# A change to a kernel

A Trainium2 kernel in raw Bass. Each change is traced through the code before it is run; then its result is given, and at the end why.

## The inputs

From the reference program:

~~~python
kernel_name = 'mk_gnn_preln_d1_gnn_r64_4a9130'
~~~

The reference program's inputs, by name, type and shape:

~~~text
x: float32 [50000, 256]
src: int32 [12500]
dst: int32 [12500]
edge_type_2: int32 [12500]
edge_weight: float32 [12500]
L0_gnn_W_src: float32 [256, 256]
L0_gnn_W_dst: float32 [256, 256]
L0_gnn_att_src: float32 [2, 8, 32]
L0_gnn_att_dst: float32 [2, 8, 32]
L0_gnn_bias: float32 [256]
L0_gnn_ln1_g: float32 [256]
L0_gnn_ln1_b: float32 [256]
L0_gnn_ln2_g: float32 [256]
L0_gnn_ln2_b: float32 [256]
L0_gnn_ffn_W1: float32 [1024, 256]
L0_gnn_ffn_b1: float32 [1024]
L0_gnn_ffn_W2: float32 [256, 1024]
L0_gnn_ffn_b2: float32 [256]
~~~

## The kernel

This version passes the check below. Parts that the changes do not touch are left out, as marked.

~~~python
from contextlib import ExitStack
import numpy as np
import concourse.bass as bass
from concourse import mybir
F32 = mybir.dt.float32
F32R = mybir.dt.float32r
I32 = mybir.dt.int32
ALU = mybir.AluOpType
ACT = mybir.ActivationFunctionType
AX = mybir.AxisListType.X
P = 128
TG = 4
GR = TG * P
HEADS = 8
BLOCKS = P // HEADS
EPS = 1e-5
BIG = 1e30
class Step:
    def __init__(self, k, off, turn=2):
        self.k, self.off, self.turn = k, off, turn
    def __add__(self, d):
        return Step(self.k, self.off + d, self.turn)
    def __sub__(self, d):
        return Step(self.k, self.off - d, self.turn)
    @property
    def n(self):
        return self.turn * self.k + self.off
    def before(self, bufs):
        return (self.turn // bufs) * self.k + self.off // bufs
    @property
    def half(self):
        return self.before(2)
    @property
    def par(self):
        return self.off % 2
    def exists(self, count):
        return not isinstance(self.n, int) or 0 <= self.n < count
def chunks(j):
    return [Step(j.k, 2 * j.off + q, 2 * j.turn) for q in range(2)]
def wait_count(eng, sem, count):
    if not (isinstance(count, int) and count <= 0):
        eng.wait_ge(sem, count)
AB = 4
LAG = 2
XB = 4
RB = 4
MB = 4
SB = 20
SBN = 6
RO = 4
ENDS_KEPT = 4
SPLITS = 9
NB = 4
TURN_AT = (1, 8)
PLACE_AT = range(4, 49, 3)
RSTD_AT = (len(PLACE_AT) + 8, len(PLACE_AT) + 18, len(PLACE_AT) + 58)
STATS2_AT = 12
RELU2_AT = 26
def steps(eng, body, first, last, lo, hi, turn=2):
    for s in range(first, lo):
        body(Step(0, s, turn))
    if hi > lo:
        with eng.Fori(lo // turn, hi // turn) as k:
            for s in range(turn):
                body(Step(k, s, turn))
    for s in range(max(lo, hi), last):
        body(Step(0, s, turn))
def build(nc, x, ends_cols, next_cols, type_cols, weight_cols, dst_line, w_src_t, w_dst_t,
          att_src, att_dst, bias, g1, b1, g2, b2, g1_cols, b1_cols, w1_t, ffn_b1_cols, w2_t, ffn_b2, out):
    NROWS, D = x.shape
    NT = NROWS // P
    NG = NT // TG
    NCH = next_cols.shape[1]
    EP = NCH * P
    BW = EP // BLOCKS
    NPAIR = NCH // 2
    C = D // HEADS
    KC = D // P
    F = w1_t.shape[1]
    MF = F // P
    SC = 2 * HEADS
    WV = D + 2 * SC
    EMPTY = EP
    SQ = 32
    QS = P // SQ
    NQ = GR // SQ
    assert D == KC * P and NT % TG == 0 and NCH % 2 == 0 and NCH < P and EP % BLOCKS == 0 and NPAIR > max(RELU2_AT, PLACE_AT[-1]) and NCH > RSTD_AT[2] and D == 2 * P and QS * KC * SQ == D
    sums = nc.dram_tensor("sums", (EP + P, D), F32, kind="Internal").ap()
    row_of = [nc.dram_tensor(f"row_of_{i}", (NROWS + P, 1), I32, kind="Internal").ap() for i in range(RB)]
    msgs = nc.dram_tensor("msgs", (EP, D), F32, kind="Internal").ap()
    line = nc.dram_tensor("line", (EP + 2, 1), I32, kind="Internal").ap()
    s_src = nc.dram_tensor("s_src", (EP, 1), I32, kind="Internal").ap()
    s_type = nc.dram_tensor("s_type", (EP, 1), I32, kind="Internal").ap()
    s_weight = nc.dram_tensor("s_weight", (EP, 1), I32, kind="Internal").ap()
    h_rows = [nc.dram_tensor(f"h_rows_{i}", (GR, D), F32, kind="Internal").ap() for i in range(2)]
    z_rows = [nc.dram_tensor(f"z_rows_{i}", (GR, D), F32, kind="Internal").ap() for i in range(2)]
# ... lines 97 to 99 left out
    with ExitStack() as ctx:
        def sb(name, shape, dt=F32):
            return ctx.enter_context(nc.sbuf_tensor(name, shape, dt))
        def sem(name):
            return ctx.enter_context(nc.semaphore(name))
# ... lines 105 to 129 left out
        ARENA = 23552
        arena = sb("arena", [P, ARENA])
        used = [0]
        def part(dims, dt=None):
            n = int(np.prod(dims))
            a = arena[:, used[0]:used[0] + n]
            used[0] += n
            assert used[0] <= ARENA
            if dt is not None:
                a = a.bitcast(dt)
            if len(dims) == 2:
                a = a.rearrange("p (a b) -> p a b", a=dims[0])
            if len(dims) == 3:
                a = a.rearrange("p (a b c) -> p a b c", a=dims[0], b=dims[1])
            return a
# ... lines 145 to 163 left out
        starts_here, whole, fin_keep, gin_keep = (part([NCH]) for _ in range(4))
# ... lines 165 to 181 left out
        prob = part([2 * HEADS, P])
        rec_out = arena[:, records_at:records_at + 2 * RO * D].rearrange("p (a b) -> p a b", a=2 * RO)
        assert 2 * RO * D <= 2 * HEADS * P
        fix_ends = prob[:, 0:4, :].rearrange("p (a h) e -> p a (h e)", a=2)
        fix_rec = prob[:, 4:6, :].rearrange("p h e -> p (h e)")
# ... lines 187 to 195 left out
        used[0] = edges_end
        all_dst, all_num = part([EP], I32), part([BW], I32)
        w1, w2, w_lift = part([KC, F]), part([MF, D]), part([KC, D])
        cmp_a = xb[:, 0, :, :].rearrange("p t d -> p (t d)")[:, 0:BW]
# ... lines 200 to 219 left out
        def pb(name):
            return ctx.enter_context(nc.psum_tensor(name, [P, 2, 512], F32))
        ps_t, ps_x, ps_f, ps_a = pb("ps_t"), pb("ps_x"), pb("ps_f"), pb("ps_a")
        (weights_in, rows_in, cols_in, consts, setup_step, hidden_in, hidden_pe, hidden_made, proj_hi_ready, weights_split, line_in,
# ... lines 224 to 226 left out
         scan_step, ends_ready, ends_turned, carry_ready, carry_turned, diff_ready, exp_ready, sums_ready, sums_carried, coef_ready, coef_turned, coef_out,
         vals_ready, line_turned, distance_made, eq_ready, agg_done, rec_made, fix_in, fix_step, fix_pe, fix_made, fix_stored, target_ready, target_step, node_rows_set,
         sp_gate, pool_gate, dve_gate, node_rows_in,
         n_stats, n_prepared, n_pow, n_scaled, nh_ready, nt_turned, nt_hi, nt_lo, lifted,
# ... lines 231 to 238 left out
         scan_step ends_ready ends_turned carry_ready carry_turned diff_ready exp_ready sums_ready sums_carried coef_ready coef_turned coef_out
         vals_ready line_turned distance_made eq_ready agg_done rec_made fix_in fix_step fix_pe fix_made fix_stored target_ready target_step node_rows_set
         sp_gate pool_gate dve_gate node_rows_in
         n_stats n_prepared n_pow n_scaled nh_ready nt_turned nt_hi nt_lo lifted
# ... lines 243 to 246 left out
        def sem_pair(name):
            return [sem(f"{name}_{i}") for i in range(2)]
        rec_in, stored = (sem_pair(n) for n in ("rec_in", "stored"))
        msg_stored = [sem(f"msg_stored_{i}") for i in range(MB)]
        agg_stored = [sem(f"agg_stored_{i}") for i in range(RO)]
        x_in = [sem(f"x_in_{i}") for i in range(NB)]
        rows_stored = [sem(f"rows_stored_{i}") for i in range(RB)]
        gathered = [sem(f"gathered_{i}") for i in range(XB)]
        msg_loaded = [sem(f"msg_loaded_{i}") for i in range(SB // 2)]
        def wide(a, dims):
            return a.to_broadcast(dims)
        def records_stored(eng):
            for i in range(RO):
                eng.wait_ge(agg_stored[i], 16 * ((NPAIR + RO - 1 - i) // RO))
        def loaded(j):
            b = j.off % SB
            return msg_soon[:, 2 * b:2 * b + 2, :] if b < SBN else msg_late[:, 2 * (b - SBN):2 * (b - SBN) + 2, :]
        def load_ends(eng, c):
            to = 2 * (NPAIR - ENDS_KEPT)
            eng.dma_start(fix_ends[c:to:2, :, :], sums[0:EP].rearrange("(j p c) d -> c j p d", p=P, c=2)[c][0:NPAIR - ENDS_KEPT, 0:P:P - 1, :]).then_inc(fix_in, 16)
        def by_quarter(a):
            return a.rearrange("p (q b f) -> p q b f", q=QS, b=KC)
        def by_half(a):
            return a.rearrange("p (b q f) -> p q b f", q=QS, b=KC)
        def acc(i):
            return ps_a if i.par == 0 else ps_t
        def node_buf(g):
            return (g.off + NPAIR) % NB
        def front_stats(eng, f):
            wait_count(eng, x_stats, TG * f.n)
            for t in range(TG):
                eng.bn_stats(stat[:, t, :], xb[:, f.off % XB, t, :]).then_inc(stat_step, 1)
            eng.wait_ge(stat_step, TG * f.n + TG)
            eng.sem_inc(dve_gate, 1)
            for t in range(TG):
                eng.bn_aggr(mv[:, f.off % 4, t, :], stat[:, t, :]).then_inc(x_stats, 1)
        def front_slots(q):
            return min(2, NPAIR - 2 * q), slice(2 * (q % 2), 2 * (q % 2) + min(2, NPAIR - 2 * q))
        def front_root(eng, q):
            pairs, at = front_slots(q)
            eng.wait_ge(x_stats, TG * (2 * q + pairs))
            eng.activation(root[:, at, :], mv[:, at, :, 1], ACT.Sqrt, bias=eps[:, :], scale=1.0).then_inc(x_root, 1)
# ... lines 289 to 305 left out
        def front_relu(eng, f):
            eng.wait_ge(x_scaled, f.n // 2 + 1)
            wait_count(eng, xt_turned, KC * (f.n - 1))
            for t in range(TG):
                eng.activation(h[:, f.par, t, :], xb[:, f.off % XB, t, :], ACT.Relu,
                               bias=shift[:, f.off % 4, t:t + 1], scale=rstd[:, f.off % 4, t:t + 1]).then_inc(h_ready, 1)
        def front_turn(eng, f):
            eng.wait_ge(h_ready, TG * f.n + TG)
            wait_count(eng, xt_lo, KC * f.n)
            for k in range(KC):
                for t in range(TG):
                    ins = eng.transpose(ps_t[:, k, t * P:(t + 1) * P], h[:, f.par, t, k * P:(k + 1) * P],
                                        ident[:, :])
                ins.then_inc(xt_turned, 1)
        def front_hi(eng, f):
            wait_count(eng, xs_done, TG * (f.n - 1))
            for k in range(KC):
                eng.wait_ge(xt_turned, KC * f.n + k + 1)
                eng.copy(zt[0][:, f.par, k, :], ps_t[:, k, :]).then_inc(xt_hi, 1)
        def front_lo(eng, f):
            wait_count(eng, xs_done, TG * (f.n - 1))
            for k in range(KC):
                eng.wait_ge(xt_hi, KC * f.n + k + 1)
                eng.tensor_tensor(zt[1][:, f.par, k, :], ps_t[:, k, :], zt[0][:, f.par, k, :].bitcast(F32),
                                  ALU.subtract).then_inc(xt_lo, 1)
# ... lines 331 to 347 left out
        PAIR_LOOP = (NPAIR, NPAIR, XB)
        SUM_LOOP = (NPAIR, NPAIR, SB)
        NODE_LOOP = (NG, NG, 4)
        block = ctx.enter_context(nc.Block())
        @block.sync
        def _(sp):
# ... lines 354 to 358 left out
            def quarter(q):
                return slice(SQ * q, SQ * q + SQ)
            def rows_of(a, q):
                return a.rearrange("(q b f) n -> q f b n", q=QS, b=KC)[q]
            def cols_of(a, q):
                return a.rearrange("o (q b f) -> q f (b o)", q=QS, b=KC)[q]
# ... lines 365 to 367 left out
            sp.dma_start(hidden_bias[:, :], ffn_b1_cols).then_inc(hidden_in, 16)
            sp.dma_start(w2, w2_t.rearrange("(m p) n -> p m n", p=P)).then_inc(rows_in, 16)
            for q in range(QS):
                sp.dma_start(w_lift[quarter(q)], rows_of(w_src_t, q)).then_inc(rows_in, 16)
                sp.dma_start(g1_col[quarter(q)], cols_of(g1, q), allow_slow_non_contiguous=True).then_inc(rows_in, 16)
            for n, a in enumerate((bias, g1, b1, g2, b2, ffn_b2)):
                sp.dma_start(rows[:, n, :], a.to_broadcast([P, D])).then_inc(rows_in, 16)
            sp.wait_ge(line_in, 16)
            sp.wait_ge(in_order, 1)
            sp.dma_start(line_ch[0:NCH, :], bass.AP(line.tensor, 0, [[P, NCH], [1, P + 2]])).then_inc(line_ch_in, 16)
            sp.wait_ge(empty_set, 1)
            sp.wait_ge(rows_in, 16 * (7 + 2 * QS))
            sp.dma_start(sums[EMPTY:EMPTY + P, :], rows[:, 0, :]).then_inc(empty_stored, 16)
            for i in range(RB):
                sp.dma_start(row_of[i][0:NROWS, :].rearrange("(p t) o -> p (t o)", p=P), node_rows[:, :]).then_inc(rows_cleared, 16)
            def load_nodes(g):
                b = node_buf(g)
                if g.n < NB:
                    sp.wait_ge(h_ready, TG * (NPAIR - NB + g.n + 1))
                wait_count(sp, nh_ready, TG * (g.n - NB + 1))
                sp.sem_inc(sp_gate, 1)
                wait_count(sp, x_res_ready, g.n - NB + 1)
                sp.dma_start(xb[:, b, :, :], x_tiles[:, bass.ds(TG * g.n, TG), :]).then_inc(x_in[b], 16)
            def pair(j):
                if not j.exists(NPAIR):
                    return
                sp.wait_ge(msg_made, 2 * j.n + 2)
                sp.dma_start(msgs.rearrange("(j p c) d -> j p c d", p=P, c=2)[j.n],
                             msg_out[:, j.off % MB, :, :]).then_inc(msg_stored[j.off % MB], 16)
                g = j.n - (NPAIR - NB - 2)
                if 0 <= g < NB:
                    load_nodes(Step(0, g, 4))
            steps(sp, pair, 0, NPAIR, *PAIR_LOOP)
            def load_pair(j):
                if not j.exists(NPAIR):
                    return
                b = j.off % SB
                if j.n < SBN:
                    sp.wait_ge(msg_stored[j.n % MB], 16 * (j.n // MB + 1))
                if j.n == SBN:
                    sp.wait_ge(alpha_ready, 1)
                    for i in range(MB):
                        sp.wait_ge(msg_stored[i], 16 * ((NPAIR + MB - 1 - i) // MB))
                wait_count(sp, agg_done, j.n + 1 - SB)
                sp.dma_start(loaded(j), msgs.rearrange("(j p c) d -> j p c d", p=P, c=2)[j.n]).then_inc(msg_loaded[b // 2], 16)
            def sum_pair(j):
                load_pair(j + SB - 1)
                if not j.exists(NPAIR):
                    return
                b = 2 * (j.off % RO)
                if j.n == NPAIR - 1:
                    for k in range(NPAIR - ENDS_KEPT - RO, NPAIR - ENDS_KEPT):
                        sp.wait_ge(agg_stored[k % RO], 16 * (k // RO + 1))
                    for c in range(2):
                        load_ends(sp, c)
                sp.wait_ge(rec_made, j.n + 1)
                if j.n >= NPAIR - ENDS_KEPT:
                    for c in range(2):
                        sp.dma_start(fix_ends[2 * j.n + c:2 * j.n + c + 1, :, :], rec_out[0:P:P - 1, b + c, :]).then_inc(fix_in, 16)
                sp.dma_start(sums[0:EP].rearrange("(j p c) d -> j p c d", p=P, c=2)[j.n],
                             rec_out[:, b:b + 2, :]).then_inc(agg_stored[j.off % RO], 16)
            steps(sp, sum_pair, 1 - SB, NPAIR, *SUM_LOOP)
            def quarters(n, tile, rows_n, stored_n, landed, turned, to):
                wait_count(sp, landed, 64 * (n - 1))
                sp.dma_start(rows_n[n % 2].rearrange("(t p) d -> p t d", p=P), tile).then_inc(stored_n, 16)
                sp.wait_ge(stored_n, 16 * (n + 1))
                wait_count(sp, turned, n)
                for q in range(QS):
                    sp.dma_start(to[SQ * q:SQ * q + SQ, :, :], rows_n[n % 2].rearrange("(j n) (q e) -> q n j e", n=SQ, q=QS)[q]).then_inc(landed, 16)
            def nodes(i):
                g, o, n, b = i + 4, i - 1, i + 1, i + 3
                if g.exists(NG) and g.n >= NB:
                    load_nodes(g)
                if n.exists(NG) and n.n >= 1:
                    sp.wait_ge(z_ready, n.n + 1)
                    quarters(n.n - 1, z, z_rows, z_stored, z_quarters, z_turned, zq)
                if b.exists(NG):
                    sp.wait_ge(nh_ready, TG * b.n + TG)
                    quarters(b.n - 2, h[:, b.par, :, :], h_rows, h_stored, h_quarters, h_turned, hq)
                if o.exists(NG):
                    sp.wait_ge(out_ready, o.n + 1)
                    sp.dma_start(out_tiles[:, bass.ds(TG * o.n, TG), :], ob[:, o.par, :, :]).then_inc(stored[o.par], 16)
            steps(sp, nodes, -1, NG + 1, *NODE_LOOP)
            sp.wait_ge(stored[0], 16 * ((NG + 1) // 2))
            if NG > 1:
                sp.wait_ge(stored[1], 16 * (NG // 2))
        @block.gpsimd
        def _(pool):
            pool.memset(ident[:, :], 0.0).then_inc(consts, 1)
            pool.memset(ones[:, :], 1.0).then_inc(consts, 1)
            pool.memset(eps[:, :], EPS).then_inc(consts, 1)
            pool.memset(minus_half[:, :], -0.5).then_inc(consts, 1)
            pool.memset(node_rows[:, :], EMPTY).then_inc(empty_set, 1)
            pool.iota(target_i, pattern=[[P, NCH]], base=0, channel_multiplier=1).then_inc(consts, 1)
            pool.iota(place_i.rearrange("p (j c) -> p j c", c=2), pattern=[[2 * P, NPAIR], [1, 2]], base=0, channel_multiplier=2).then_inc(consts, 1)
            pool.iota(chunk_i[:, 0:1], pattern=[[1, 1]], base=0, channel_multiplier=1).then_inc(consts, 1)
            pool.iota(chunk_i[:, 1:2], pattern=[[1, 1]], base=EP + 1, channel_multiplier=1).then_inc(consts, 1)
            pool.memset(bounds, 1.0).then_inc(consts, 1)
            pool.iota(flag_i, pattern=[[1, 1]], base=NROWS, channel_multiplier=1).then_inc(consts, 1)
            pool.wait_ge(consts, 10)
            pool.affine_select(out=ident[:, :], in_=ident[:, :], compare_op=ALU.not_equal, fill=1.0, base=0,
                               pattern=[[-1, P]], channel_multiplier=1).then_inc(consts, 1)
            pool.affine_select(out=upper, in_=bounds[:, 0, :], compare_op=ALU.is_gt, fill=0.0, base=0,
                               pattern=[[1, NCH]], channel_multiplier=-1).then_inc(consts, 1)
            pool.affine_select(out=lower, in_=bounds[:, 1, :], compare_op=ALU.is_gt, fill=0.0, base=0,
                               pattern=[[-1, NCH]], channel_multiplier=1).then_inc(consts, 1)
            pool.wait_ge(flag_done, 1)
            pool.wait_ge(line_in, 16)
            pool.wait_ge(cols_in, 16 * 4)
            disorder = pool.value_load(flag_i[0:1, 0:1], min_val=0, max_val=EP)
            with pool.If(disorder > 0):
                pool.wait_ge(weights_split, 2 * KC)
                pool.dma_start(all_dst, line_row[0:1, 1:EP + 1].to_broadcast([P, EP])).then_inc(all_in, 16)
                pool.iota(all_num, pattern=[[1, BW]], base=0, channel_multiplier=0).then_inc(num_ready, 1)
                pool.wait_ge(ranked, 2)
                pool.wait_ge(all_in, 16)
                pool.wait_ge(num_ready, 1)
                with pool.Fori(0, NCH) as c:
                    for n, a in enumerate((rank_i, rank1_i, src_i, dst_i, type_i, ew.bitcast(I32))):
                        pool.tensor_copy(moved[:, n:n + 1], a[:, bass.ds(c, 1)]).then_inc(moved_copied, 1)
                    pool.wait_ge(moved_copied, 6 * c + 6)
                    pool.sem_inc(pool_gate, 1)
                    for to, at, n in ((s_src, 0, 2), (line, 1, 3), (s_type, 0, 4), (s_weight, 0, 5)):
                        pool.indirect_dma_start(to, bass.IndirectOffsetOnAxis(ap=moved[:, at:at + 1], axis=0),
                                                moved[:, n:n + 1], None).then_inc(sorted_out, 16)
                    pool.wait_ge(sorted_out, 64 * c + 64)
                    pool.sem_inc(pool_gate, 1)
                for to, of in ((src_i, s_src), (dst_i, line[1:EP + 1]), (next_i, line[2:EP + 2]), (type_i, s_type),
                               (ew.bitcast(I32), s_weight)):
                    pool.dma_start(to, of.rearrange("(c p) o -> p (c o)", p=P), allow_slow_non_contiguous=True).then_inc(sorted_in, 16)
                pool.wait_ge(sorted_in, 16 * 5)
            pool.memset(flag_f, 0.0).then_inc(in_order, 1)
            def gather(j):
                if not j.exists(NPAIR):
                    return
                b = j.off % XB
                for t in range(TG):
                    wait_count(pool, h_ready, TG * (j.n - XB) + t + 1)
                    at = edge_ends[:, 2 * j.n + t % 2, 1 - t // 2:2 - t // 2]
                    pool.indirect_dma_start(xb[:, b, t, :], None, x,
                                            bass.IndirectOffsetOnAxis(ap=at, axis=0)).then_inc(gathered[b], 16)
            def place(c):
                if c.n in RSTD_AT:
                    input_rstd(Step(0, RSTD_AT.index(c.n), 4))
                b = c.off % RB
                wait_count(pool, rows_stored[b], 16 * c.before(RB))
                pool.sem_inc(pool_gate, 1)
                pool.indirect_dma_start(row_of[b], bass.IndirectOffsetOnAxis(ap=records[:, c.n, 0:1], axis=0),
                                        records[:, c.n, 1:2], None).then_inc(rows_stored[b], 16)
            def input_rstd(g):
                pool.wait_ge(n_prepared, 2 * g.n + 2)
                wait_count(pool, nh_ready, TG * (g.n - 1))
                pool.tensor_tensor(n_rstd[:, g.par, :], n_var[:, g.par, :], minus_half[:, 0:TG], ALU.pow).then_inc(n_pow, 1)
                pool.wait_ge(n_pow, g.n + 1)
                pool.tensor_tensor(n_shift[:, g.par, :], n_mm[:, g.par, :], n_rstd[:, g.par, :], ALU.mult).then_inc(n_scaled, 1)
            def pair(j):
                gather(j)
                if j.n == PLACE_AT[0]:
                    pool.wait_ge(target_ready, 1)
                    pool.wait_ge(rows_cleared, 16 * RB)
                if j.n in PLACE_AT:
                    place(Step(0, PLACE_AT.index(j.n), NCH))
            pool.wait_ge(in_order, 1)
            steps(pool, pair, 0, NPAIR, *PAIR_LOOP)
            steps(pool, place, len(PLACE_AT), NCH, NCH, NCH, RB)
            for i in range(RB):
                pool.wait_ge(rows_stored[i], 16 * ((NCH + RB - 1 - i) // RB))
            pool.wait_ge(rec_made, 1)
            for to, of in zip([node_rows[:, :]] + [other_rows[:, i, :] for i in range(RB - 1)], row_of):
                pool.dma_start(to, of[0:NROWS, :].rearrange("(p t) o -> p (t o)", p=P)).then_inc(node_rows_in, 16)
            def gather_records(g):
                wait_count(pool, rec_in[g.par], 64 * g.half)
                wait_count(pool, y_made, 2 * (g.n - 1))
                pool.sem_inc(pool_gate, 1)
                for t in range(TG):
                    at = node_rows[:, TG * g.n + t:TG * g.n + t + 1]
                    pool.indirect_dma_start(rec[:, g.par, t, :], None, sums,
                                            bass.IndirectOffsetOnAxis(ap=at, axis=0)).then_inc(rec_in[g.par], 16)
            def first_rstd(n):
                pool.wait_ge(y_prepared, 2 * n.n + 2)
                wait_count(pool, z_ready, n.n)
                pool.tensor_tensor(y_rstd, y_var, minus_half[:, 0:TG], ALU.pow).then_inc(y_pow, 1)
                pool.wait_ge(y_pow, n.n + 1)
                pool.tensor_tensor(y_shift, y_mm, y_rstd, ALU.mult).then_inc(y_scaled, 1)
            def second_rstd(o):
                pool.wait_ge(u_prepared, o.n + 1)
                pool.tensor_tensor(u_rstd, u_var, minus_half[:, 0:TG], ALU.pow).then_inc(u_scaled, 1)
            def input_residual(n):
                b = node_buf(n)
                pool.wait_ge(x_in[b], 16 * (n.before(NB) + 1))
                wait_count(pool, out_ready, n.n - NB + 1)
                pool.tensor_tensor(x_res[:, n.off % NB], xb[:, b, :, :], wide(rows[:, 4:5, :], [P, TG, D]), ALU.add).then_inc(x_res_ready, 1)
            def first_residual(n):
                pool.wait_ge(z_ready, n.n + 1)
                wait_count(pool, u_ready, 2 * (n.n - 1))
                if n.n == 0:
                    for t in range(TG):
                        ins = pool.tensor_tensor(by_quarter(res[:, n.par, t, :]), by_half(z[:, t, :]), by_quarter(rows[:, 1, :]), ALU.mult)
                    ins.then_inc(res_part, 1)
                else:
                    pool.tensor_tensor(res[:, n.par], z, wide(rows[:, 1:2, :], [P, TG, D]), ALU.mult).then_inc(res_part, 1)
                pool.wait_ge(res_part, n.n + 1)
                pool.tensor_tensor(res[:, n.par], res[:, n.par], wide(rows[:, 2:3, :], [P, TG, D]), ALU.add).then_inc(res_ready, 1)
            def input_lo(a):
                pool.wait_ge(nt_hi, KC * a.n + KC)
                pool.tensor_tensor(xt[1][:, :, :], h_t, xt[0][:, :, :].bitcast(F32), ALU.subtract).then_inc(nt_lo, KC)
            def z_rest(n):
                pool.wait_ge(zt_hi, KC * n.n + KC)
                pool.tensor_tensor(zt[1][:, n.par, :, :], z_t, zt[0][:, n.par, :, :].bitcast(F32), ALU.subtract).then_inc(zt_lo, KC)
            def nodes(i):
# ... lines 578 to 597 left out
                if n.n > 1 and n.exists(NG):
                    z_rest(n)
            input_residual(Step(0, 0, 4))
            pool.wait_ge(fix_made, 1)
            records_stored(pool)
            pool.wait_ge(empty_stored, 16)
            pool.wait_ge(masks_made, 1)
            pool.indirect_dma_start(sums, bass.IndirectOffsetOnAxis(ap=fix_pos[0:NCH, :], axis=0), fix_rec[0:NCH, :], None).then_inc(fix_stored, 16)
            input_residual(Step(0, 1, 4))
            pool.wait_ge(node_rows_set, RB - 1)
            pool.wait_ge(fix_stored, 16)
            for g in range(2):
                gather_records(Step(0, g, 4))
            steps(pool, nodes, -1, NG + 1, *NODE_LOOP)
        @block.scalar
        def _(act):
# ... lines 614 to 624 left out
            def ffn_hi():
                act.wait_ge(setup_step, 16 + KC + 1 + D // SQ)
                for k in range(KC):
                    act.copy(lift[0][:, k, :], w_lift[:, k, :]).then_inc(proj_hi_ready, 1)
                for k in range(KC):
                    act.copy(ffn1[0][:, k, :], w1[:, k, :]).then_inc(proj_hi_ready, 1)
                act.copy(ffn2[0][:, :, :], w2).then_inc(proj_hi_ready, 1)
# ... lines 632 to 652 left out
            def input_relu(a):
                act.wait_ge(n_scaled, a.n + 1)
                wait_count(act, nt_turned, KC * min(a.n - 1, 2))
                wait_count(act, h_stored, 16 * (a.n - 3))
                for t in range(TG):
                    to, of = h[:, a.par, t, :], xb[:, node_buf(a), t, :]
                    act.activation(by_half(to) if a.n < 2 else to, by_quarter(of) if a.n < 2 else of, ACT.Relu,
                                   bias=n_shift[:, a.par, t:t + 1], scale=n_rstd[:, a.par, t:t + 1]).then_inc(nh_ready, 1)
            act.wait_ge(alpha_turned, 1)
            act.copy(cand[0:NCH], ps_t[0:NCH, :, :].rearrange("p k (q e) -> p (k q) e", q=4)).then_inc(alpha_copied, 1)
            for g in range(2):
                input_relu(Step(0, g, 4))
            act.wait_ge(diff_ready, 2)
            act.activation(prob[0:NCH], prob[0:NCH], ACT.Exp).then_inc(exp_ready, 1)
            act.activation(unread[:, :], ones[:, :], ACT.Gelu)
            def equals(j):
                act.wait_ge(line_turned, j.n + 1)
                wait_count(act, agg_done, j.n - 1)
                two = slice(2 * j.par, 2 * j.par + 2)
                for q in range(2):
                    act.activation(distance[:, 2 * j.par + q, :], ps_f[:, j.par, q * P:(q + 1) * P], ACT.Abs,
                                   bias=minus_dst[:, 2 * j.n + q:2 * j.n + q + 1], scale=1.0).then_inc(distance_made, 1)
                act.wait_ge(distance_made, 2 * j.n + 2)
                act.activation(eq[:, two, :], distance[:, two, :], ACT.Relu, bias=ones[:, :], scale=-1.0).then_inc(eq_ready, 1)
            def gelu(i, m):
                n = MF * i.n + m
                act.wait_ge(f_done, n + 1)
                wait_count(act, act_used, n + 1 - AB)
                act.activation(act_hi[:, m % AB, :], ps_f[:, m % 2, :], ACT.Gelu, bias=hidden_bias[:, m:m + 1]).then_inc(act_hi_ready, 1)
                act.activation(ps_f[:, m % 2, :], ps_f[:, m % 2, :], ACT.Gelu, bias=hidden_bias[:, m:m + 1]).then_inc(act_f_ready, 1)
            def input_hi(a):
                wait_count(act, lifted, TG * a.n)
                if a.n >= 2:
                    act.wait_ge(h_turned, a.n - 1)
                    act.copy(xt[0][:, :, :], h_t).then_inc(nt_hi, KC)
                    return
                for k in range(KC):
                    act.wait_ge(nt_turned, KC * a.n + k + 1)
                    act.copy(xt[0][:, k, :], ps_t[:, k, :]).then_inc(nt_hi, 1)
            def first_norm(n):
                act.wait_ge(y_scaled, n.n + 1)
                wait_count(act, zt_turned, KC * min(n.n, 1))
                wait_count(act, z_stored, 16 * (n.n - 1))
                wait_count(act, res_part, n.n)
                for t in range(TG):
                    to, of = z[:, t, :], y[:, t, :]
                    ins = act.activation(by_half(to) if n.n == 0 else to, by_quarter(of) if n.n == 0 else of, ACT.Identity, bias=y_shift[:, t:t + 1],
                                         scale=y_rstd[:, t:t + 1])
                ins.then_inc(z_ready, 1)
            def z_hi(n):
                wait_count(act, f_done, MF * (n.n - 1))
                if n.n >= 1:
                    act.wait_ge(z_turned, n.n)
                    act.copy(zt[0][:, n.par, :, :], z_t).then_inc(zt_hi, KC)
                    return
                for k in range(KC):
                    act.wait_ge(zt_turned, KC * n.n + k + 1)
                    act.copy(zt[0][:, n.par, k, :], ps_t[:, k, :]).then_inc(zt_hi, 1)
            def nodes(i):
                n, a, b = i + 1, i + 2, i + 3
                on, norm, front = i.exists(NG), n.exists(NG), a.exists(NG)
                if not on and norm:
                    first_norm(n)
                    z_hi(n)
                if not on:
                    return
                for m in range(MF):
                    if m == 2 and norm:
                        first_norm(n)
                    if m == 4 and front:
                        input_hi(a)
                    if m == 6 and b.exists(NG):
                        input_relu(b)
                    if m == 6 and norm:
                        z_hi(n)
                    gelu(i, m)
            def sum_pair(j):
                equals(j)
                if j.n - 1 in TURN_AT:
                    input_hi(Step(0, TURN_AT.index(j.n - 1), 4))
                if j.n == RELU2_AT:
                    input_relu(Step(0, 2, 4))
            act.wait_ge(masks_made, 1)
            steps(act, sum_pair, 0, NPAIR, *SUM_LOOP)
            steps(act, nodes, -1, NG, *NODE_LOOP)
        @block.vector
        def _(dve):
            def link(ins, s, n):
                ins.then_inc(s, 1)
                dve.wait_ge(s, n)
            dve.wait_ge(cols_in, 16 * 4)
            dve.wait_ge(consts, 13)
            link(dve.tensor_copy(trash, flag_i), flag_sum, 1)
            link(dve.tensor_tensor(target_f, dst_i, next_i, ALU.is_gt), flag_sum, 2)
            dve.tensor_reduce(flag_f, target_f, AX, ALU.add).then_inc(flag_sum, 1)
            dve.wait_ge(flag_pe, 1)
            dve.tensor_copy(flag_i[0:1, :], ps_a[0:1, 0, 0:1]).then_inc(flag_done, 1)
            dve.wait_ge(weights_in, 16 * 6)
            n = 0
            for k in range(KC):
                for v in range(4):
                    w = w_src if v < 2 else w_dst
                    link(dve.tensor_tensor(att_prod, w[:, k, :], att[:, v, :], ALU.mult), setup_step, n + 1)
                    link(dve.tensor_reduce(proj_f[:, k, v * HEADS:(v + 1) * HEADS], att_prod.rearrange("p (h c) -> p h c", h=HEADS),
                                           AX, ALU.add), setup_step, n + 2)
                    n += 2
            for c0, c1, of in ((0, D, w_src), (D, WV, proj_f)):
                for k in range(KC):
                    dve.wait_ge(proj_hi_ready, k + 1 if c0 == 0 else KC + k + 1)
                    dve.tensor_tensor(proj[1][:, k, c0:c1], of[:, k, :], proj[0][:, k, c0:c1].bitcast(F32), ALU.subtract).then_inc(weights_split, 1)
            def ffn_scale():
                dve.wait_ge(rows_in, 16 * (7 + 2 * QS))
                for k in range(KC):
                    dve.tensor_scalar(w1[:, k, :], w1[:, k, :], g1_col[:, k:k + 1], None, ALU.mult).then_inc(setup_step, 1)
                dve.tensor_tensor(rows[:, 2, :], rows[:, 2, :], rows[:, 5, :], ALU.add).then_inc(setup_step, 1)
                for q in range(QS):
                    for k in range(KC):
                        p, c = slice(SQ * q, SQ * q + SQ), SQ * (KC * q + k)
                        dve.tensor_tensor(w_lift[p, k, c:c + SQ], w_lift[p, k, c:c + SQ], ident[p, p], ALU.add).then_inc(setup_step, 1)
            def ffn_lo():
                dve.wait_ge(proj_hi_ready, 4 * KC + 1)
                for k in range(KC):
                    dve.tensor_tensor(lift[1][:, k, :], w_lift[:, k, :], lift[0][:, k, :].bitcast(F32), ALU.subtract).then_inc(weights_split, 1)
                for k in range(KC):
                    dve.tensor_tensor(ffn1[1][:, k, :], w1[:, k, :], ffn1[0][:, k, :].bitcast(F32), ALU.subtract).then_inc(weights_split, 1)
                dve.tensor_tensor(ffn2[1][:, :, :], w2, ffn2[0][:, :, :].bitcast(F32), ALU.subtract).then_inc(weights_split, 1)
            link(dve.tensor_copy(dst_f[:, 1:NCH + 1], dst_i), flag_sum, 4)
            disorder = dve.value_load(flag_i[0:1, 0:1], min_val=0, max_val=EP)
            with dve.If(disorder > 0):
                dve.tensor_copy(number_f, target_i).then_inc(rank_step, 1)
                dve.wait_ge(all_in, 16)
                dve.wait_ge(num_ready, 1)
                with dve.Fori(0, NCH) as c:
                    ops = 3 * BLOCKS + 1
                    mine, num = dst_f[:, bass.ds(c + 1, 1)], number_f[:, bass.ds(c, 1)]
                    for q in range(BLOCKS):
                        at = slice(q * BW, (q + 1) * BW)
                        dve.wait_ge(rank_step, ops * c + 3 * q + 1)
                        dve.tensor_scalar(cmp_a, all_dst[:, at], mine, None, ALU.is_lt, ALU.add,
                                          accum_out=counts[:, 2 * q:2 * q + 1]).then_inc(rank_step, 1)
# ... lines 793 to 811 left out
            def message(j):
                src = ps_f if j.par == 0 else ps_a
                wait_count(dve, msg_stored[j.off % MB], 16 * j.before(MB))
                dve.wait_ge(xs_out, 2 * j.n + 2)
                for q in range(2):
                    dve.scalar_tensor_tensor(out=msg_out[:, j.off % MB, q, :], in0=src[:, q, 0:D], scalar=ew[:, 2 * j.n + q:2 * j.n + q + 1],
                                             in1=base[:, 2 * j.par + q, :], op0=ALU.mult, op1=ALU.subtract).then_inc(msg_made, 1)
            def input_stats(g):
# ... lines 820 to 831 left out
            def pair(j):
                if (j + 3).exists(NPAIR):
                    dve.wait_ge(gathered[(j + 3).off % XB], 64 * ((j + 3).before(XB) + 1))
                    front_stats(dve, j + 3)
                if j.n == -2:
                    dve.wait_ge(line_ch_in, 16)
                    dve.tensor_copy(line_f[0:NCH], line_ch[0:NCH]).then_inc(bounds_step, 1)
                if j.n == NPAIR - 2:
                    input_stats(Step(0, 0, 4))
                if (j + 1).exists(NPAIR):
                    front_lo(dve, j + 1)
# ... lines 843 to 867 left out
            def step(ins):
                count[0] += 1
                ins.then_inc(mask_step, 1)
            def settle():
                dve.wait_ge(mask_step, count[0])
            C = slice(0, NCH)
# ... lines 874 to 889 left out
            def masks_limits():
                settle()
                step(dve.memset(keep_f[C, 0:1], 0.0))
                step(dve.memset(keep_b[C, P - 1:P], 0.0))
                step(dve.tensor_tensor(up[C], up[C], upper[C], ALU.mult))
                step(dve.tensor_tensor(down[C], down[C], lower[C], ALU.mult))
                step(dve.tensor_scalar(starts_here, starts_here, -BIG, None, ALU.mult))
                step(dve.tensor_scalar(whole, whole, -BIG, None, ALU.mult))
                step(dve.tensor_scalar(not_first[C], in_first[C], BIG, -BIG, ALU.mult, ALU.add))
                step(dve.tensor_scalar(not_last[C], in_last[C], BIG, -BIG, ALU.mult, ALU.add))
                step(dve.tensor_reduce(first_n[C], in_first[C], AX, ALU.add))
            def masks_carried():
                settle()
                step(dve.tensor_scalar(reset_f[C], keep_f[C], BIG, -BIG, ALU.mult, ALU.add))
                step(dve.tensor_scalar(reset_b[C], keep_b[C], BIG, -BIG, ALU.mult, ALU.add))
                step(dve.tensor_tensor(fin_keep[:, 1:NCH], starts_here[:, 1:NCH], whole[:, 0:NCH - 1], ALU.add))
                step(dve.tensor_tensor(gin_keep[:, 0:NCH - 1], starts_here[:, 1:NCH], whole[:, 1:NCH], ALU.add))
                step(dve.tensor_scalar(fixed[C], first_n[C], float(P), goes_on[C], ALU.is_equal, ALU.mult))
                step(dve.memset(fin[0:HEADS, 0:1], -BIG))
                step(dve.memset(gin[0:HEADS, NCH - 1:NCH], -BIG))
                step(dve.tensor_scalar(first_n[C], first_n[C], 2.0, -2.0, ALU.mult, ALU.add))
                step(dve.tensor_scalar(flag_i[C], chunk_i[C, 0:1], 1, None, ALU.bitwise_and))
# ... lines 912 to 944 left out
            dve.sem_inc(alpha_ready, 1)
            input_stats(Step(0, 1, 4))
            ticks = [0]
            def tick(ins):
                ticks[0] += 1
                ins.then_inc(scan_step, 1)
                dve.wait_ge(scan_step, ticks[0])
            C = slice(0, NCH)
            def scan(to, mask, of, first, op0, op1, turn=1):
                for hd in range(HEADS):
                    dve.tensor_tensor_scan(to[C, hd, ::turn], mask[C, ::turn], of[C, hd, ::turn], first, op0, op1).then_inc(scan_step, 1)
                ticks[0] += HEADS
                dve.wait_ge(scan_step, ticks[0])
# ... lines 958 to 1002 left out
            def weigh(j):
                b = j.off % SB
                dve.wait_ge(msg_loaded[b // 2], 32 * j.before(SB) + (32 if (j - j.n % 2 + 1).exists(NPAIR) else 16))
                m = loaded(j).rearrange("p c (h d) -> p c h d", h=HEADS)
                dve.tensor_tensor(m, m, alpha[:, 2 * j.n:2 * j.n + 2, :].rearrange("p c (h o) -> p c h o", o=1).to_broadcast([P, 2, HEADS, D // HEADS]),
                                  ALU.mult).then_inc(vals_ready, 1)
            def record(j):
                dve.wait_ge(agg_done, j.n + 1)
                wait_count(dve, agg_stored[j.off % RO], 16 * j.before(RO))
                dve.tensor_tensor(rec_out[:, 2 * (j.off % RO):2 * (j.off % RO) + 2, :], ps_a[:, j.par, :].rearrange("p (c d) -> p c d", c=2),
                                  wide(rows[:, 0:1, :], [P, 2, D]), ALU.add).then_inc(rec_made, 1)
            def sum_pair(j):
                if j.exists(NPAIR):
                    weigh(j)
                if (j - 1).exists(NPAIR):
                    record(j - 1)
                if j.n - 2 in TURN_AT:
                    input_lo(Step(0, TURN_AT.index(j.n - 2), 4))
                if j.n == STATS2_AT:
                    input_stats(Step(0, 2, 4))
            def lift_add(n):
                wait_count(dve, z_ready, n.n)
                dve.wait_ge(rec_in[n.par], 64 * (n.half + 1))
                dve.sem_inc(dve_gate, 1)
                for k in range(2):
                    dve.wait_ge(lifted, TG * n.n + 2 * k + 2)
                    dve.tensor_tensor(y[:, 2 * k:2 * k + 2, :], ps_x[:, k, :].rearrange("p (t d) -> p t d", t=2),
                                      rec[:, n.par, 2 * k:2 * k + 2, :], ALU.add).then_inc(y_made, 1)
            def first_stats(n):
                dve.wait_ge(y_made, 2 * n.n + 2)
                for t in range(TG):
                    dve.bn_stats(y_stat[:, t, :], y[:, t, :]).then_inc(y_stats, 1)
                dve.wait_ge(y_stats, 2 * TG * n.n + TG)
                dve.sem_inc(dve_gate, 1)
                for t in range(TG):
                    dve.bn_aggr(y_mv[:, t, :], y_stat[:, t, :]).then_inc(y_stats, 1)
                dve.wait_ge(y_stats, 2 * TG * n.n + 2 * TG)
                wait_count(dve, y_scaled, n.n)
                dve.tensor_scalar(y_var, y_mv[:, :, 1], EPS, None, ALU.add).then_inc(y_prepared, 1)
                dve.tensor_scalar(y_mm, y_mv[:, :, 0], -1.0, None, ALU.mult).then_inc(y_prepared, 1)
            def turn(n, landed, of, to, turned):
                dve.wait_ge(landed, 64 * (n + 1))
                dve.transpose(to.rearrange("p k n -> p (k n)"), of.rearrange("p j (k f) -> p k j f", k=KC)).then_inc(turned, 1)
            def turn_input(a):
                wait_count(dve, nt_lo, KC * a.n)
                turn(a.n - 2, h_quarters, hq, h_t, h_turned)
            def turn_z(n):
                wait_count(dve, zt_lo, KC * n.n)
                turn(n.n - 1, z_quarters, zq, z_t, z_turned)
            def input_lo(a):
                for k in range(KC):
                    dve.wait_ge(nt_hi, KC * a.n + k + 1)
                    dve.tensor_tensor(xt[1][:, k, :], ps_t[:, k, :], xt[0][:, k, :].bitcast(F32), ALU.subtract).then_inc(nt_lo, 1)
            def z_rest(n):
                for k in range(KC):
                    dve.wait_ge(zt_hi, KC * n.n + k + 1)
                    dve.tensor_tensor(zt[1][:, n.par, k, :], ps_t[:, k, :], zt[0][:, n.par, k, :].bitcast(F32),
                                      ALU.subtract).then_inc(zt_lo, 1)
            def add_ffn(o):
                dve.wait_ge(act_used, MF * o.n + MF)
                dve.wait_ge(res_ready, o.n + 1)
                wait_count(dve, out_ready, o.n)
                for k in range(2):
                    dve.tensor_tensor(u[:, 2 * k:2 * k + 2, :], acc(o)[:, k, :].rearrange("p (t d) -> p t d", t=2),
                                      res[:, o.par, 2 * k:2 * k + 2, :], ALU.add).then_inc(u_ready, 1)
            def second_stats(o):
                dve.wait_ge(u_ready, 2 * o.n + 2)
                for t in range(TG):
                    dve.bn_stats(u_stat[:, t, :], u[:, t, :]).then_inc(u_stats, 1)
                dve.wait_ge(u_stats, 2 * TG * o.n + TG)
                dve.sem_inc(dve_gate, 1)
                for t in range(TG):
                    dve.bn_aggr(u_mv[:, t, :], u_stat[:, t, :]).then_inc(u_stats, 1)
                dve.wait_ge(u_stats, 2 * TG * o.n + 2 * TG)
                wait_count(dve, u_scaled, o.n)
                dve.tensor_scalar(u_var, u_mv[:, :, 1], EPS, None, ALU.add).then_inc(u_prepared, 1)
            def centre(o):
                for t in range(TG):
                    dve.scalar_tensor_tensor(out=u[:, t, :], in0=u[:, t, :], scalar=u_mv[:, t, 0:1], in1=rows[:, 3, :],
                                             op0=ALU.subtract, op1=ALU.mult).then_inc(out_step, 1)
            def finish(o):
                dve.wait_ge(u_scaled, o.n + 1)
                wait_count(dve, stored[o.par], 16 * o.half)
                dve.wait_ge(out_step, TG * o.n + TG)
                dve.wait_ge(x_res_ready, o.n + 1)
                for t in range(TG):
                    ins = dve.scalar_tensor_tensor(out=ob[:, o.par, t, :], in0=u[:, t, :], scalar=u_rstd[:, t:t + 1],
                                                   in1=x_res[:, o.off % NB, t, :], op0=ALU.mult, op1=ALU.add)
                ins.then_inc(out_ready, 1)
            def act_rest(i, m):
                n = MF * i.n + m
                dve.wait_ge(act_f_ready, n + 1)
                wait_count(dve, act_used, n + 1 - AB)
                dve.tensor_tensor(act_lo[:, m % AB, :], ps_f[:, m % 2, :], act_hi[:, m % AB, :].bitcast(F32),
                                  ALU.subtract).then_inc(act_lo_ready, 1)
# ... lines 1098 to 1149 left out
        def _(pe):
# ... lines 1151 to 1159 left out
            def pair(j):
                if j.n == 1:
                    pe.wait_ge(hidden_made, 1)
                for t in range(TG):
                    if j.exists(NPAIR):
                        front_project(pe, j, t, WV if t < 2 else D + SC)
                    if t == 1 and (j + 1).exists(NPAIR):
                        front_turn(pe, j + 1)
# ... lines 1168 to 1195 left out
            def line(j):
                wait_count(pe, distance_made, 2 * (j.n - 1))
                for q in range(2):
                    at = 2 * j.n + q + 1
                    ins = pe.transpose(ps_f[:, j.par, q * P:(q + 1) * P], dst_f[:, at:at + 1].to_broadcast([P, P]), ident[:, :])
                ins.then_inc(line_turned, 1)
            def sum_pair(j):
                if (j + 1).exists(NPAIR):
                    line(j + 1)
                if j.exists(NPAIR):
                    pe.wait_ge(eq_ready, j.n + 1)
                    pe.wait_ge(vals_ready, j.n + 1)
                    wait_count(pe, rec_made, j.n - 1)
                    for q in range(2):
                        ins = pe.matmul(ps_a[:, j.par, q * D:(q + 1) * D], eq[:, 2 * j.par + q, :], loaded(j)[:, q, :],
                                        start=True, stop=True, skip_group_check=True)
                    ins.then_inc(agg_done, 1)
                if j.n in TURN_AT:
                    turn_input(Step(0, TURN_AT.index(j.n), 4))
                if j.n == TURN_AT[0] + 3:
                    for t in range(TG):
                        lift_tile(Step(0, 0, 4), t)
            def ffn1_piece(i, m):
                n = MF * i.n + m
                if m == 0:
                    pe.wait_ge(zt_lo, KC * i.n + KC)
                wait_count(pe, act_lo_ready, n - 1)
                j = 0
                for k in range(KC):
                    for a, b in ((0, 0), (0, 1), (1, 0)):
                        ins = pe.matmul(ps_f[:, m % 2, :], ffn1[a][:, k, m * P:(m + 1) * P], zt[b][:, i.par, k, :],
                                        start=(j == 0), stop=(j == 3 * KC - 1))
                        j += 1
                ins.then_inc(f_done, 1)
# ... lines 1230 to 1242 left out
            def turn_input(a):
                pe.wait_ge(nh_ready, TG * a.n + TG)
                wait_count(pe, zt_lo, KC * (a.n - 1))
                for k in range(KC):
                    for t in range(TG):
                        ins = pe.transpose(ps_t[:, k, t * P:(t + 1) * P], h[:, a.par, t, k * P:(k + 1) * P], ident[:, :])
                    ins.then_inc(nt_turned, 1)
# ... lines 1250 to 1262 left out
            def turn_z(n, front):
                pe.wait_ge(z_ready, n.n + 1)
                pe.wait_ge(nt_lo, KC * (n + front).n + KC)
                for k in range(KC):
                    for t in range(TG):
                        ins = pe.transpose(ps_t[:, k, t * P:(t + 1) * P], z[:, t, k * P:(k + 1) * P], ident[:, :])
                    ins.then_inc(zt_turned, 1)
# ... lines 1270 to 1289 left out
            pe.wait_ge(fix_step, 1)
            pe.wait_ge(rec_made, NPAIR)
            pe.matmul(ps_a[0:NCH, 0, 0:D], up[0:NCH, :], fix_ends[0:NCH, 1, :], start=True, stop=True).then_inc(fix_pe, 1)
            steps(pe, nodes, -1, NG + 1, *NODE_LOOP)
def kernel(x, src, dst, edge_type_2, edge_weight, L0_gnn_W_src, L0_gnn_W_dst, L0_gnn_att_src, L0_gnn_att_dst,
# ... lines 1295 to 1305 left out
    def padded(v, fill):
        return np.concatenate([v, np.full(ep - e, fill, v.dtype)])
    def columns(v, parts=P):
        return np.ascontiguousarray(v.reshape(-1, parts).T)
# ... lines 1310 to 1335 left out
    args = {k: nc.dram_tensor(f"in_{k}", v.shape, mybir.dt.from_np(v.dtype), kind="ExternalInput").ap()
            for k, v in put.items()}
    out = nc.dram_tensor("out_0", (rows, d), F32, kind="ExternalOutput").ap()
# ... lines 1339 to 1342 left out
~~~

## The check

Each version is built for the chip and then run in the instruction-level simulator with its race detector on. The run must end, and the outputs must be finite and agree with the reference within bounds. A version can fail by a data race, a semaphore race, a deadlock, NaN or inf, wrong values, a read of memory that it has not written, or a refusal by the build. The simulator fills memory that was never written with NaN and refuses most reads of bytes that still belong to an earlier tile. The race detector takes semaphore waits and drains, with what follows from them, as order. Queue order serves between TensorE's matmuls and transposes, except in the row-tile case below; on another engine it does not order a compute instruction's write after an earlier compute instruction's read, whatever the distance. It also counts as data races, when nothing orders them, two engines on one PSUM bank and 32-partition quadrant, reads included; two matmuls from different row tiles of one tiling mode into one bank and quadrant; and two Pool instructions in which different Q7 cores both read or both write the same 16 partitions, the cores being counted from each operand's start partition. A wait on an engine's compute instruction covers its earlier compute instructions. Most reads of SBUF or PSUM bytes last written under another tensor's name are refused, padding included.

## Change 1, to the kernel above

~~~diff
--- before.py
+++ after.py
@@ -420,12 +420,10 @@
                         sp.wait_ge(agg_stored[k % RO], 16 * (k // RO + 1))
                     for c in range(2):
                         load_ends(sp, c)
-                sp.wait_ge(rec_made, j.n + 1)
                 if j.n >= NPAIR - ENDS_KEPT:
+                    sp.wait_ge(rec_made, j.n + 1)
                     for c in range(2):
                         sp.dma_start(fix_ends[2 * j.n + c:2 * j.n + c + 1, :, :], rec_out[0:P:P - 1, b + c, :]).then_inc(fix_in, 16)
-                sp.dma_start(sums[0:EP].rearrange("(j p c) d -> j p c d", p=P, c=2)[j.n],
-                             rec_out[:, b:b + 2, :]).then_inc(agg_stored[j.off % RO], 16)
             steps(sp, sum_pair, 1 - SB, NPAIR, *SUM_LOOP)
             def quarters(n, tile, rows_n, stored_n, landed, turned, to):
                 wait_count(sp, landed, 64 * (n - 1))
@@ -447,6 +445,7 @@
                 if o.exists(NG):
                     sp.wait_ge(out_ready, o.n + 1)
                     sp.dma_start(out_tiles[:, bass.ds(TG * o.n, TG), :], ob[:, o.par, :, :]).then_inc(stored[o.par], 16)
+            records_stored(sp)
             steps(sp, nodes, -1, NG + 1, *NODE_LOOP)
             sp.wait_ge(stored[0], 16 * ((NG + 1) // 2))
             if NG > 1:
@@ -732,8 +731,17 @@
                     input_hi(Step(0, TURN_AT.index(j.n - 1), 4))
                 if j.n == RELU2_AT:
                     input_relu(Step(0, 2, 4))
+                if j.n >= 2:
+                    store_records(j - 2)
+            def store_records(j):
+                b = 2 * (j.off % RO)
+                act.wait_ge(rec_made, j.n + 1)
+                act.dma_start(sums[0:EP].rearrange("(j p c) d -> j p c d", p=P, c=2)[j.n],
+                              rec_out[:, b:b + 2, :]).then_inc(agg_stored[j.off % RO], 16)
             act.wait_ge(masks_made, 1)
             steps(act, sum_pair, 0, NPAIR, *SUM_LOOP)
+            for k in (NPAIR - 2, NPAIR - 1):
+                store_records(Step(0, k))
             steps(act, nodes, -1, NG, *NODE_LOOP)
         @block.vector
         def _(dve):
~~~

### Trace

1. The diff, in order.
 - SP `sum_pair`: `wait_ge(rec_made, j.n + 1)` moves under `j.n >= NPAIR - ENDS_KEPT`.
 - SP loses the store of `rec_out[:, b:b + 2, :]` to `sums`, with its increment of `agg_stored[j.off % RO]`.
 - SP gains `records_stored(sp)` before its node loop.
 - ACT `sum_pair` gains `store_records(j - 2)` for `j.n >= 2`. The helper waits on `rec_made`, issues the same store and increments the same semaphore.
 - ACT stores pairs NPAIR-2 and NPAIR-1 after its loop.
 No tile, bank or shape changes.

2. Is each pair stored exactly once? `SUM_LOOP` is `(NPAIR, NPAIR, SB)`, so `steps` unrolls everything with k = 0. ACT at j=2 stores pair 0, at j=26 pair 24, and at j=NPAIR-1 pair NPAIR-3. The tail stores NPAIR-2 and NPAIR-1. `Step(0, k)` has turn 2, but with k = 0 its `n` equals its `off`, so both the slot `off % RO` and the row index are right. Final totals per slot equal those in `records_stored`. The closure is defined before `steps` calls it, and a plain copy may be issued from ACT: the Trainium skill places hardware descriptor generation on both SP and ACT (DMA: Bandwidth & Descriptors).

3. Is the source written before each store and kept until it has landed? The store of pair j waits for `rec_made >= j+1`, which DVE's `record(j)` raises. Pair 4 reuses slot 0: `record(4)` waits `agg_stored[0] >= 16 * 1`, reached only when pair 0's store has landed. Pair 5 does the same with slot 1. The two queues involved no longer matter, because completion is what DVE waits for.

4. Can ACT's new wait close a cycle? At j=2 ACT has issued `equals(2)` and waits `rec_made >= 1`. `record(0)` runs in DVE's `sum_pair(1)` after `weigh(1)`; it needs `agg_done >= 1`, thus PE's matmul 0, which needs `eq_ready >= 1` and `vals_ready >= 1`. Both precede. PE's `line(1)` needs `distance_made` of no later pair.
 A middle trip, j=8: ACT waits `rec_made >= 7`. `record(6)` needs matmul 6 (`eq_ready` 7, already issued) and `agg_stored[2] >= 16`, pair 2's store, issued by ACT at j=4.
 The last trip: `record(NPAIR-1)` needs the store of NPAIR-5, issued at j=NPAIR-3. The tail waits then complete.

5. The turn work interleaves with this. `TURN_AT` is (1, 8). PE turns input 0 at j=1, ACT runs `input_hi` at j=2 before `store_records(0)`, and DVE runs `input_lo` at j=3 after `record(2)`. DVE's `record(2)` needs matmul 2 and no store, since `wait_count` skips a count of 0. For 8: ACT's `input_hi` at j=9 comes before its wait for `rec_made >= 8`; DVE's `input_lo` at j=10 follows `record(9)`, which needs `equals(9)` and the store of pair 5, issued at ACT j=7. PE's `lift_tile` at j=4 has its waits left out, so only the visible `input_lo` of j=3 can be checked. At j=26 `input_relu` waits for pool's `n_scaled`. Pool's places do not wait for records before that, and DVE's `input_stats` for it sits at j=12. No cycle appears.

6. What did the removed `rec_made` wait order for the loads? SP can now reach load J sooner. Load 20, into slot 0, still waits `agg_done >= 1`. PE's matmul 0 waited for `vals_ready`, so both DVE's in-place weighing and PE's read of slot 0 are finished. For load 39, slot 19, `agg_done >= 20` serves equally. Loads 1 to 19 have no recycled slot, and those from SBN on are behind `alpha_ready`. The loaded bytes are safe.

7. Does the same removal disturb `msg_loaded`, shared by two slots? Formerly load 20 followed `rec_made >= 1`, hence after `weigh(1)`. Now load 20 may raise `msg_loaded[0]` from 32 to 48 before `weigh(1)` waits for 32. That is a real loss of order. DVE had already observed 32 in `weigh(0)`, because the count asks for both loads of the couple, so `weigh(1)` cannot be satisfied early. Load 21 needs `agg_done >= 2`, after `weigh(1)`. `weigh(20)` waits for 64, meaning loads 0, 1, 20 and 21 all landed. No alternative increment can meet a wait, since the bound was known full before the extra increment could be issued. This remains the delicate spot for a strict detector.

8. `load_ends` reads `sums` rows of pairs 0 to NPAIR-5. SP waits for the stores of NPAIR-8 to NPAIR-5, one per slot. Could the store of NPAIR-4 fill in for NPAIR-8 on the same semaphore? Its issue needs `record(NPAIR-4)`, which waits for NPAIR-8's full count, so it cannot. Earlier stores in each slot are ordered by the same chain. ACT issues NPAIR-5 at j=NPAIR-3, without needing SP's `fix_in`. PE's matmuls for those pairs need only loads which SP has already issued, so this wait is live.

9. `fix_ends` from `rec_out` for the last four pairs: `rec_made` is still waited for in that branch. Nothing in the loop rewrites those four slots, and two DMAs reading one source are harmless. At j=NPAIR-4 to NPAIR-2 these copies write partitions disjoint from those of `load_ends`, which ends at 2*(NPAIR-4). The former use of `prob` as scores is over before DVE's first `record`, and SP's `agg_stored` and `rec_made` waits here follow DVE's records.

10. Later uses. Pool's scatter into `sums` comes after `records_stored(pool)` and `empty_stored`, and its gathers wait for `fix_stored`. SP's node DMAs might land on the arena that `rec_out` occupies; the offsets are left out, but `records_stored(sp)` precedes them all and so covers the ACT reads. It needs only ACT's stores, which need DVE's records, not SP's nodes. The neighbouring ACT work, `first_norm` and after, follows the stores' issue and depends through `y_scaled` on pool's gathers, which are behind the records' completion.

11. Weighing: the stores keep their data, slots, counts and completion chain, and no deadlock appears. The riskiest new access is ACT's DMA read of `rec_out` against DVE's reuse four pairs later, closed by `wait_count(dve, agg_stored[j.off % RO], 16 * j.before(RO))`. The leftover risk is a semaphore complaint about `msg_loaded` in step 7, where the value cannot mislead any wait. The forecast is a pass.

Verdict before the run: it passes the check (chance of passing: 69 in 100).

### Result

The version passed the check.

## Why change 1 passed

A near version failed with a data race:

~~~text
RaceCondition: Single-core race (core 0)
WRITE(arena) without proper synchronization with prior op READ(arena) that updates agg_stored_0 to 208, but this WRITE only waited on agg_stored_0 >= 192. Both are SDMA packets (numbered per (queue, engine) ring, over the whole run, in the order their producers registered them): prior is packets on HWDGE queue of Activation (qActDynamicHW) engines 0,1,2,3,4,5,6,7,8,9,10,11,12,13,14,15 (#54 on engine 0); current is packets on HWDGE queue of SP (qSPDynamicHW) engines 0,1,2,3,4,5,6,7,8,9,10,11,12,13,14,15 (#148 on engine 0): different DMA queues, and nothing but a waited semaphore orders packets  [cut]
[cut]
~~~

From that version to this one:

~~~diff
--- before.py
+++ after.py
@@ -446,4 +446,5 @@
                     sp.wait_ge(out_ready, o.n + 1)
                     sp.dma_start(out_tiles[:, bass.ds(TG * o.n, TG), :], ob[:, o.par, :, :]).then_inc(stored[o.par], 16)
+            records_stored(sp)
             steps(sp, nodes, -1, NG + 1, *NODE_LOOP)
             sp.wait_ge(stored[0], 16 * ((NG + 1) // 2))
~~~

The weak place is the handover from the record loop to SP's node loop, because the stores of `rec_out` now sit on ACT's queue. The next SP phase issues DMAs through `nodes`. Its first trip reaches `quarters(b.n - 2, ...)` with `b.n` = 2. That needs only `nh_ready` >= 12, which ACT's `input_relu(Step(0, 2, 4))` supplies around `RELU2_AT`, long before the last stores. The quarter loads into `hq` are thus the likely writers of `arena`; the message names no tile and the layout is left out.

The near version lacks only `records_stored(sp)`. SP's last wait on `agg_stored` there is the `load_ends` one, `agg_stored[k % RO]` for pairs NPAIR-8 to NPAIR-5. The message fits: 192 is the twelfth store of slot 0, pair 44, and 208 the thirteenth, pair 48, still being read by ACT's queue. `rec_made` shows that the record was computed, not that its store has finished reading. `records_stored(sp)` waits for the full count of every slot.

In the starting kernel SP issued both DMAs on its own queue, the likely protection there. The deciding rule is the message's, "nothing but a waited semaphore orders packets" across queues, and the Trainium skill's DMA page likewise gives the completion semaphore as the ordering a kernel author has.

On a chip. No chip run of this version is shown, and a pass in the simulator leaves that open.

The trace in hindsight. Step 10 decided it: it closed the hazard that the near run exhibits. It rested on left-out arena offsets, and step 11 ranked DVE's slot reuse as riskier instead.

One overstatement in step 10: `records_stored(sp)` "precedes them all". The first NB = 4 node loads are issued earlier, by `load_nodes` in SP's first `pair` loop, before any record store. The wait precedes every DMA of the node loop.

Step 9's claim on scores rests partly on left-out lines. The counts recheck: pair 2's store at j=4, `weigh(20)` at 64, `load_ends` on NPAIR-8 to NPAIR-5. The pass settles step 7's doubt over `msg_loaded` for the checker, and step 5's over the unseen `lift_tile` waits.

To carry over. When DMA reads of a buffer move to another issuing queue, list the old queue's later DMA writes that may reuse those bytes, and check that it waits for the full completion count of the last reads, not just an earlier count or the producer's semaphore.
